# A change to a kernel

A Trainium2 kernel in Tile for eight cores. Each change is traced through the code before it is run; then its result is given, and at the end why.

## The inputs

From the reference program:

~~~python
kernel_name = 'mk_seq_preln_d2_jaxref_r8_e19150'
~~~

The reference program's inputs, by name, type and shape, before any split over the cores:

~~~text
L0_attn_x: bfloat16 [4, 1024, 128]
L0_attn_W_qkv: bfloat16 [384, 128]
L0_attn_W_out: bfloat16 [128, 128]
L0_ffn_w_freq_real: bfloat16 [128, 128]
L0_ffn_w_freq_imag: bfloat16 [128, 128]
L0_ffn_bias: bfloat16 [128]
L1_attn_Wq: bfloat16 [8, 8]
L1_attn_Wk: bfloat16 [8, 8]
L1_attn_Wv: bfloat16 [8, 8]
L1_attn_Wu: bfloat16 [128, 128]
L1_attn_bu: bfloat16 [128]
L1_ffn_wg1: bfloat16 [128, 32]
L1_ffn_bg1: bfloat16 [32]
L1_ffn_wg2: bfloat16 [32, 8]
L1_ffn_w_in: bfloat16 [8, 128, 256]
L1_ffn_w_out: bfloat16 [8, 256, 128]
~~~

## The kernel

This version passes the check below. Parts that the changes do not touch are left out, as marked.

~~~python
import ml_dtypes
import numpy as np
import concourse.bass as bass
from concourse import mybir
from concourse.libnrt import (
    PhysicalAddress,
    get_dma_mask_from_physical,
    logical_to_physical_core_id,
)
BF = mybir.dt.bfloat16
F32 = mybir.dt.float32
ACTF = mybir.ActivationFunctionType
ALU = mybir.AluOpType
AX = mybir.AxisListType
POOL = mybir.EngineType.Pool
EPS = 1e-5
NODE = 128
BIG = 3.3e38
SAFE = 1e30
def input_shard_spec():
    return {}
def _consts():
    p = np.arange(128)
    ident = np.eye(128, dtype=np.float32)
# ... lines 25 to 44 left out
def kernel(tc, ins, outs):
# ... lines 46 to 60 left out
    ):
        wide = tc.psum_pool(name="sps", bufs=3)
        sps = wide.__enter__()
        def keep(shape, dt, name):
            return kp.tile(shape, dt, name=name)
        xv = ins["L0_attn_x"].rearrange("b (m p two) d -> b two p m d", p=128, two=2)
        X = keep([128, 2, 4, 128], BF, "X")
# ... lines 68 to 70 left out
        def xload(src, m0, m1):
            side = par if src == 0 else 1 - par
            nc.sync.dma_start(
                out=X[:, src, m0:m1, :],
                in_=xv[bass.ds(bat, 1), bass.ds(side, 1), :, m0:m1, :].rearrange("b t p m d -> p (b t m) d"),
            )
# ... lines 77 to 110 left out
        ident = cb[:, 0:128]
# ... lines 112 to 118 left out
        G = [keep([128, 4, 2, 130 if m == 0 else 128], BF, f"G{m}") for m in range(4)]
        R = [keep([128, 128], BF, f"R{m}") for m in range(4)]
# ... lines 121 to 129 left out
        VP = [keep([128, 4, 4, 8, 2, 9], BF, f"VP{l}") for l in range(2)]
        PD = keep([128, 8, 384], BF, "PD")
        nc.gpsimd.memset(VP[0][:, 0].rearrange("p a b c d -> p (a b c d)"), 0.0)
        def v_ones(l, eng):
            for i in range(2):
                rows = slice(64 * i, 64 * i + 64)
                col = lambda k: VP[l][rows, :, :, :, k, 8].rearrange("p a b c -> p (a b c)")
                eng.memset(col(i), 1.0)
                eng.memset(col(1 - i), 0.0)
# ... lines 139 to 151 left out
        Mx = keep([128, 128], BF, "Mx")
        bd = keep([128, 3, 128], BF, "bd")
        KP = [[keep([128, 4, 2, 64], BF, f"KP{l}{m}") for m in range(4)] for l in range(2)]
        QM = [[keep([128, 8, 128], BF, f"QM{l}{m}") for m in range(4)] for l in range(2)]
        XT = [[keep([128, 4, 2, 32], BF, f"XT{l}{m}") for m in range(4)] for l in range(2)]
        XD = [[keep([128, 4, 2, 64], BF, f"XD{l}{m}") for m in range(4)] for l in range(2)]
        XS = [keep([128, 128], BF, f"XS{m}") for m in range(4)]
        XT3 = keep([128, 4, 128], BF, "XT3")
        OB = ops.tile([128, 512], F32, name="OB")
        O = OB[:, 0:288].rearrange("p (b h d) -> p b h d", b=2, h=16)
        X2 = [keep([128, 128], F32, f"x2b{m}") for m in range(4)]
        X3 = [keep([128, 128], F32, f"x3_{m}") for m in range(4)]
        GT = keep([128, 4, 8], F32, "GT")
        slow = [False]
        last_exp = [None]
        AUX = ops.tile([128, 512], F32, name="AUX")
        turn = [0]
        lane = [None]
        def view(ap, shape, dt):
            ap = ap[0 : shape[0], :]
            if dt == BF:
                ap = ap.bitcast(BF)
            ap = ap[:, 0 : int(np.prod(shape[1:]))]
            return ap if len(shape) == 2 else ap.rearrange("p (a b) -> p a b", b=shape[2])
        def ms1(shape, dt, name):
            if lane[0] is None:
                turn[0] ^= 1
            k = turn[0] if lane[0] is None else lane[0]
            return view(AUX[:, 256 + 128 * k : 384 + 128 * k], shape, dt)
        held = [False]
        def big(shape, dt, name):
            assert not held[0]
            held[0] = lane[0] is not None
            return view(AUX[:, 0:256], shape, dt)
        def give():
            held[0] = False
        def ln_stats(xs):
            n = len(xs)
            st = wp.tile([128, n, 6], F32, tag=f"st{n}", name="st")
            ag = wp.tile([128, n, 2], F32, tag=f"ag{n}", bufs=4, name="ag")
            for i, x in enumerate(xs):
                nc.vector.bn_stats(st[:, i, :], x)
            for i in range(n):
                nc.vector.bn_aggr(ag[:, i, :], st[:, i, :])
            ve = wp.tile([128, n], F32, tag=f"ve{n}", name="ve")
            nc.vector.tensor_scalar_add(ve[:], ag[:, :, 1], EPS)
            rs = wp.tile([128, n], F32, tag=f"rs{n}", bufs=4, name="rs")
            nc.gpsimd.tensor_tensor(rs[:], ve[:], nhalf[:, 0:n], ALU.pow)
            return ag, rs
        def ln_apply(xs, outs_, ag, rs):
            for i, (x, o) in enumerate(zip(xs, outs_)):
                nc.vector.tensor_scalar(
                    o, x, ag[:, i, 0:1], rs[:, i : i + 1], op0=ALU.subtract, op1=ALU.mult
                )
        def layernorm(xs, outs_):
            ln_apply(xs, outs_, *ln_stats(xs))
        def qk_mm(l, m, qp, kp_):
            xt = XT[l][m]
            wq, wk = [(wt if l == 0 else bd)[:, i, :] for i in range(2)]
            nc.tensor.matmul(
                qp.rearrange("p (a b) -> p a b", a=4), lhsT=wq, rhs=xt[:, :, 0, :], start=True, stop=True
            )
            nc.tensor.matmul(
                kp_, lhsT=wk, rhs=xt[:].rearrange("p a b c -> p (a b c)"), start=True, stop=True
            )
        def v_mm(l, m, tiles, pv):
            wv = (wt if l == 0 else bd)[:, 2, :]
            for k, i in enumerate(tiles):
                nc.tensor.matmul(
                    pv[:, k, :], lhsT=XD[l][m][:, i].rearrange("p a b -> p (a b)"), rhs=wv, start=True, stop=True
                )
        def x_dup(l, m):
            nc.gpsimd.tensor_copy(
                XD[l][m][:], XT[l][m][:].rearrange("p a s c -> p a (s c)").unsqueeze(2).broadcast_to([128, 4, 2, 64])
            )
        def q_copy(qp):
            qs = wp.tile([128, 128], BF, tag="qs", bufs=6, name="qs")
            nc.vector.tensor_copy(qs[:], qp)
            return qs
        def q_mask(l, m, qs, a, b, eng=None):
            (eng or nc.vector).tensor_tensor(
                QM[l][m][:, a:b, :], qs[:].unsqueeze(1).broadcast_to([128, b - a, 128]), hm[:, a:b, :], ALU.mult
            )
        def v_copy(l, m, i, pv):
            nc.vector.tensor_tensor(
                VP[l][:, m, i : i + 2, :, :, 0:8].rearrange("p a b c d -> p (a b) c d"),
                pv.rearrange("p a (b c d) -> p (a b) c d", c=2, d=8),
                halfm.unsqueeze(1).unsqueeze(3).broadcast_to([128, 16, 2, 8]), ALU.mult,
            )
        def k_copy(l, m, kk):
            nc.vector.tensor_tensor(
                KP[l][m][:], kk.rearrange("p (a c) -> p a c", a=4).unsqueeze(2).broadcast_to([128, 4, 2, 64]),
                oddm.unsqueeze(1).unsqueeze(3).broadcast_to([128, 4, 2, 64]), ALU.mult,
            )
        later = []
        def qkv(l, m, qk=None):
            mine = qk is None
            x_dup(l, m)
            if mine:
                while held[0]:
                    yield
                    yield
                qk = ms1([128, 128], F32, "qq"), big([128, 256], F32, "kk")
                qk_mm(l, m, *qk)
            yield
            qs = q_copy(qk[0])
            if (l, m) in ((0, 1), (1, 3)):
                q_mask(l, m, qs, 0, 4)
                q_mask(l, m, qs, 4, 8)
            else:
                for a in range(0, 8, 4):
                    later.append(((l, m), lambda a=a: q_mask(l, m, qs, a, a + 4, nc.gpsimd)))
            k_copy(l, m, qk[1])
            if mine:
                give()
            yield
            for i in range(0, 4, 2):
                while held[0]:
                    yield
                    yield
                pv = big([128, 2, 128], F32, "vv")
                v_mm(l, m, range(i, i + 2), pv)
                yield
                v_copy(l, m, i, pv)
                give()
                yield
        def x_norm(m, ag, rs, eng=None):
            xn = wp.tile([128, 2, 128], BF, tag="xn0", bufs=4, name="xn0")
            for s_ in range(2):
                (eng or nc.vector).tensor_scalar(
                    xn[:, s_, :], X[:, s_, m, :], ag[:, s_, 0:1], rs[:, s_ : s_ + 1], op0=ALU.subtract, op1=ALU.mult
                )
            return xn
        def x_transpose(tp, xn):
            for s in range(2):
                nc.tensor.transpose(tp[:, s, :], xn[:, s, :], ident)
        def x_copy(m, tp):
            nc.vector.tensor_copy(
                XT[0][m][:].rearrange("p a s c -> p s a c"), tp.rearrange("p s (a c) -> p s a c", a=4)
            )
# ... lines 292 to 295 left out
        def x_bn(m, s_):
            nc.vector.bn_stats(st0[:, m, s_, :], X[:, s_, m, :])
        def x_aggr(m):
            for s_ in range(2):
                nc.vector.bn_aggr(ag0[:, m, s_, :], st0[:, m, s_, :])
        def x_rstd(m0, m1):
            nc.vector.tensor_scalar_add(ve0[:, m0:m1, :], ag0[:, m0:m1, :, 1], EPS)
            for m in range(m0, m1):
                nc.gpsimd.tensor_tensor(rs0[:, m, :], ve0[:, m, :], nhalf[:, 0:2], ALU.pow)
        def prep0(m):
            xn = x_norm(m, ag0[:, m], rs0[:, m])
            yield
            tp = ms1([128, 2, 128], BF, "tpx")
            x_transpose(tp, xn)
            yield
            x_copy(m, tp)
            yield
            yield from qkv(0, m)
        def freq_weights():
            yield
            while held[0]:
                yield
                yield
            ab = big([128, 2, 128], F32, "ab")
            for i, terms in enumerate((((0, 0), (1, 1)), ((1, 0), (0, 2)))):
                n = 0
                for w_, c_ in terms:
                    for part_ in range(2):
                        nc.tensor.matmul(
                            ab[:, i, :], lhsT=wf[:, w_, :], rhs=cf[:, 2 * c_ + part_, :], start=n == 0, stop=n == 3
                        )
                        n += 1
            yield
            abs_ = keep([128, 2, 2, 128], BF, "abs_")
            nc.vector.tensor_copy(abs_[:, 0], ab)
            yield
            yield
            nc.vector.tensor_tensor(abs_[:, 1], ab, abs_[:, 0], ALU.subtract)
            give()
            yield
            yield
            yield
            mm = ms1([128, 128], F32, "mm")
            n = 0
            for i, c_ in ((0, 0), (1, 2)):
                for pa, pc in ((0, 0), (0, 1), (1, 0)):
                    nc.tensor.matmul(
                        mm, lhsT=abs_[:, pa, i, :], rhs=cf[:, 2 * c_ + pc, :], start=n == 0, stop=n == 5
                    )
                    n += 1
            yield
            nc.vector.tensor_scalar_mul(Mx[:], mm, 1.0 / 128)
            yield
        def bd_weights():
            t1s = keep([8, 3, 128], BF, "t1s")
            yield
            while held[0]:
                yield
                yield
            t = big([8, 2, 128], F32, "t1"), ms1([8, 1, 128], F32, "t1")
            for i in range(3):
                nc.tensor.matmul(t[i // 2][:, i % 2, :], lhsT=w8[:, i, :], rhs=rep8, start=True, stop=True)
            yield
            nc.vector.tensor_copy(t1s[:, 0:2, :], t[0])
            nc.vector.tensor_copy(t1s[:, 2:3, :], t[1])
            give()
            yield
            yield
            yield
            while held[0]:
                yield
                yield
            t = big([128, 2, 128], F32, "t2"), ms1([128, 1, 128], F32, "t2")
            for i in range(3):
                nc.tensor.matmul(t[i // 2][:, i % 2, :], lhsT=rep8, rhs=t1s[:, i, :], start=True, stop=True)
            yield
            for i in range(2):
                n = 2 - i
                nc.vector.tensor_tensor(
                    bd[:, 2 * i : 2 * i + n, :], t[i], blockm.unsqueeze(1).broadcast_to([128, n, 128]), ALU.mult
                )
            give()
            yield
        def transposed(src, dst):
            tp = ms1([128, 128], BF, "tp")
            nc.tensor.transpose(tp[:], src, ident)
            nc.vector.tensor_copy(dst, tp[:])
        def attn_out(o, w, res, dst, slot):
            r = wp.tile([128, 16], F32, tag="r", name="r")
            nc.vector.reciprocal(r[:], o[:, :, 8])
            on = wp.tile([128, 128], BF, tag="on", name="on")
            nc.vector.tensor_tensor(
                on[:].rearrange("p (h d) -> p h d", d=8), o[:, :, 0:8],
                r[:].unsqueeze(2).broadcast_to([128, 16, 8]), ALU.mult,
            )
            yield
            tp = ms1([128, 128], BF, "tp")
            nc.tensor.transpose(tp[:], on[:], ident)
            nc.vector.scalar_tensor_tensor(
                accs[:, slot, :], o[:, :, 8], 0.0, r[:], op0=ALU.max, op1=ALU.max
            )
            yield
            ont = wp.tile([128, 128], BF, tag="ont", name="ont")
            nc.vector.tensor_copy(ont[:], tp[:])
            yield
            pr = ms1([128, 128], F32, "pr")
            nc.tensor.matmul(pr[:], lhsT=ont[:], rhs=w, start=True, stop=True)
            yield
            nc.vector.tensor_tensor(dst, pr[:], res, ALU.add)
        def mid(m):
            x1 = wp.tile([128, 128], F32, tag="x1", name="x1")
            yield from attn_out(O[:, m % 2], wt[:, 3, :], X[:, 0, m, :], x1[:], m)
            ag, rs = ln_stats([x1[:]])
            x1b = wp.tile([128, 128], F32, tag="x1b", name="x1b")
            nc.gpsimd.tensor_tensor(x1b[:], x1[:], brow[:, 0, :], ALU.add)
            yield
            yield
            yield
            yield
            xn = wp.tile([128, 128], BF, tag="xn1", name="xn")
            ln_apply([x1[:]], [xn[:]], ag, rs)
            yield
            tp = ms1([128, 128], BF, "tp")
            nc.tensor.transpose(tp[:], xn[:], ident)
            yield
            xt = wp.tile([128, 128], BF, tag="xt1", name="xt")
            nc.vector.tensor_copy(xt[:], tp)
            yield
            pr = ms1([128, 128], F32, "pr")
            nc.tensor.matmul(pr[:], lhsT=xt[:], rhs=Mx[:], start=True, stop=True)
            yield
            x2 = wp.tile([128, 128], F32, tag="x2", name="x2")
            nc.vector.tensor_tensor(x2[:], pr[:], x1b[:], ALU.add)
            ag, rs = ln_stats([x2[:]])
            nc.gpsimd.tensor_tensor(X2[m][:], x2[:], brow[:, 1, :], ALU.add)
            yield
            yield
            yield
            yield
            xn2 = wp.tile([128, 128], BF, tag="xn1", name="xn2")
            ln_apply([x2[:]], [xn2[:]], ag, rs)
            yield
            tp = ms1([128, 128], BF, "tp")
            nc.tensor.transpose(tp[:], xn2[:], ident)
            yield
            nc.vector.tensor_copy(XS[m][:], tp[:])
            send(m, lambda r: R[m][:], XS[m][:], lambda r: r ^ 1)
            nc.gpsimd.tensor_copy(XT[1][m][:, :, 0, :], XS[m][:].rearrange("p (a c) -> p a c", a=4))
            for _ in range(6):
                yield
            nc.vector.tensor_copy(XT[1][m][:, :, 1, :], R[m][:].rearrange("p (a c) -> p a c", a=4))
            yield
            yield from qkv(1, m)
        def post(m):
            yield from attn_out(O[:, m % 2], wt[:, 4, :], X2[m][:], X3[m][:], 4 + m)
            ag, rs = ln_stats([X3[m][:]])
            yield
            yield
            yield
            yield
            xn = wp.tile([128, 128], BF, tag="xn1", name="xn")
            ln_apply([X3[m][:]], [xn[:]], ag, rs)
            yield
            tp = ms1([128, 128], BF, "tp")
            nc.tensor.transpose(tp[:], xn[:], ident)
            yield
            nc.vector.tensor_copy(XT3[:, m, :], tp[:])
            yield
        units = []
        for l in range(2):
            for m in range(4):
                for j in range(4 * m + 3):
                    units.append((l, m, j // 4, j % 4, max(0, j - 4 * m + 1)))
        NU = len(units)
        sp_of, p_of, sp_done = {}, {}, set()
        ready = {}
        gens = {}
        def scores(t):
            sp_done.add(t)
            l, m, mj, i, diag = units[t]
            g = gens.get((l, m))
            while g is not None and g not in over and g not in started:
                fill()
                part()
                part()
            while any(k == (l, m) for k, _ in later):
                later.pop(0)[1]()
            sp = sps.tile([128, 8, 128], F32, tag="sps", name="sp")
            if diag == 3:
                sp = sp[:].rearrange("p a b -> p (a b)")[:, 0:512].rearrange("p (a b) -> p a b", b=64)
                parts = [(0, 32, 32, 1, 0, 8), (32, 64, 96, 3, 0, 8)]
            elif diag == 2:
                parts = [(64 * c, 64 * c + 64, 64, 1 + c, 4 * k, 4 * k + 4) for k in range(2) for c in range(2)]
            else:
                parts = [(0, 128, 0, i, 4 * k, 4 * k + 4) for k in range(2)]
            for c0, c1, q0, i, a, b in parts:
                nc.tensor.matmul(
                    sp[:, a:b, c0:c1], lhsT=KP[l][mj][:, i].rearrange("p a b -> p (a b)"),
                    rhs=QM[l][m][:, a:b, q0 : q0 + c1 - c0], start=True, stop=True,
                )
            sp = sp if diag == 3 else sp[:]
            sp_of[t] = sp if diag < 2 else sp.rearrange("p a (b c) -> p a b c", b=2)
        def edge(diag):
            if diag == 2:
                return PD[:, :, 0:256].rearrange("p a (b c) -> p a b c", b=2)[:, :, :, 64:128]
            v = PD[:].rearrange("p a (b c) -> p a b c", c=32)
            return v[:, :, 1:12:10, :]
        def expo(t):
            l, m, mj, i, diag = units[t]
            scale = (8.0 if l == 0 else 128.0) ** -0.5
            if diag >= 2:
                p, dst = PD, edge(diag)
            else:
                p = pp.tile([128, 8, 128], BF, tag="p", name="p")
                dst = p[:]
            last_exp[0] = nc.scalar.activation(dst, sp_of.pop(t), ACTF.Exp, scale=scale)
            p_of[t] = p
        def masks(t):
            l, m, mj, i, diag = units[t]
            if diag == 0:
                return
            if diag == 3:
                v = edge(3)
                nc.vector.tensor_tensor(v, v, mk[:].unsqueeze(1).unsqueeze(1).broadcast_to([128, 8, 2, 32]), ALU.min)
            else:
                v = p_of[t][:, :, 0:32] if diag == 1 else PD[:, :, 192:224]
                nc.vector.tensor_tensor(v, v, mk[:].unsqueeze(1).broadcast_to([128, 8, 32]), ALU.min)
        def values(t):
            l, m, mj, i, diag = units[t]
            p = p_of.pop(t)
            wins = {2: ((128, 2),), 3: ((0, 1), (256, 3))}.get(diag, ((0, i),))
            for at, k in wins:
                for h in range(8):
                    nc.tensor.matmul(
                        O[:, m % 2, 2 * h : 2 * h + 2, :], lhsT=p[:, h, at : at + 128], rhs=VP[l][:, mj, k, h, :, :],
                        start=mj == 0 and i == 0 and h == 0 and diag < 2, stop=diag == 3 and k == 3 and h == 7,
                        skip_group_check=True,
                    )
            if diag == 3:
                ready[(l, m)] = True
        active = [None, None]
        started = set()
        over = []
        def fill():
            for i in range(2):
                if active[i] is None and queue and queue[0][0]():
                    active[i] = queue.pop(0)[1]
        def part():
            for i in range(2):
                if active[i] is not None:
                    lane[0] = i
                    try:
                        next(active[i])
                    except StopIteration:
                        over.append(active[i])
                        active[i] = None
            lane[0] = None
        def slot(t):
            if t < NU:
                expo(t)
            if t + 2 < NU and t + 2 not in sp_done:
                scores(t + 2)
            if 0 <= t - 1 < NU:
                masks(t - 1)
            fill()
            part()
            if later:
                later.pop(0)[1]()
            if 0 <= t - 2 < NU:
                values(t - 2)
            part()
        yes = lambda: True
        queue = []
        for m in range(2, 4):
            gens[(0, m)] = prep0(m)
        for m in range(4):
            gens[(1, m)] = mid(m)
        after = lambda l, m: (lambda: ready.get((l, m), False))
# ... lines 574 to 578 left out
        SPLIT = 4
        with tc.manual_schedule(engines=engines):
            T = [sps.tile([128, 2, 512], F32, tag="sps", name=f"T{i}") for i in range(3)]
# ... lines 582 to 584 left out
            def warm(n, cols=400):
                for _ in range(n):
                    nc.tensor.matmul(T[2][:, 1, 0:cols], lhsT=ident, rhs=cb[:, 0:cols], start=True, stop=True)
# ... lines 588 to 643 left out
            x_copy(1, tp1)
            gens[(0, 1)] = qkv(0, 1)
            next(gens[(0, 1)])
            scores(2)
            x_rstd(2, 4)
            next(gens[(0, 1)])
            lane[0] = None
            started.add(gens[(0, 1)])
            scores(3)
            lane[0] = 1
            active[1] = gens[(0, 1)]
            next(gens[(0, 1)])
            lane[0] = None
            for t in range(SPLIT):
                slot(t)
        with tc.collective(
            replica_groups=[list(range(8))],
            shared_outs=[t[:] for t in R + G],
            sems=9,
        ) as cc:
            def send(k, dst, src, to, local=False, last=()):
                sem = cc.sems[k]
                for arm in tc.SwitchCoreId([POOL], n=2 * NODE):
                    me = arm.logical % 8
                    base = arm.logical - me
                    phys = lambda r: logical_to_physical_core_id(base + r, arm.node_id_4, trn_type="TRN2")
                    target = to(me)
                    if target is not None:
                        pa = PhysicalAddress.from_phys(phys(target))
                        mask = get_dma_mask_from_physical(phys(me), phys(target))
                        cc.remote_dma(
                            dst(me), src, remote_sem=sem, pid=pa.pnc, routing_id=pa.rid, dma_engine_mask=mask,
                            local_sem=cc.sems[8] if local else None,
                        )
                        if last:
                            cc.wait_inc(
                                cc.sems[8], len(last) * mask.bit_count(), acquire_for_writing=list(last),
                                block_collective=True,
                            )
                    got = [r for r in range(8) if to(r) == me]
                    if got:
                        n = sum(get_dma_mask_from_physical(phys(r), phys(me)).bit_count() for r in got)
                        cc.wait_inc(sem, n, acquire=[dst(r) for r in got])
            bad = keep([128, 128], F32, "bad")
            bads = keep([128, 17], F32, "bads")
            def own_flag(first):
                n0, n1 = (0, 7) if first else (7, 8)
                dst = bad[:, 0:112] if first else bads[:, 0:16]
                nc.vector.tensor_scalar(
                    dst, accs[:, n0:n1, :].rearrange("p a b -> p (a b)"), SAFE, 1.0, op0=ALU.is_le, op1=ALU.subtract
                )
                if first:
                    nc.vector.tensor_reduce(bads[:, 16:17], bad[:, 0:112], AX.X, ALU.add)
            def own_count():
                with nc.allow_low_precision(reason="integer counts up to 128 are exact in bf16"):
                    nc.vector.tensor_reduce(G[0][:, 0, 0, 128:129], bads[:], AX.X, ALU.add)
            def all_flag():
                fs = wp.tile([128, 1], F32, tag="fl", name="fs")
                nc.vector.tensor_reduce(fs[:], G[0][:, :, :, 128].rearrange("p a b -> p (a b)"), AX.X, ALU.add)
                fb = wp.tile([128, 1], BF, tag="fb", name="fb")
                nc.vector.tensor_copy(fb[:], fs[:])
                pf = ms1([1, 1], F32, "pf")
                nc.tensor.matmul(pf[:], lhsT=fb[:], rhs=ones[:], start=True, stop=True)
                nc.vector.tensor_scalar(flag[:], pf[:], -0.5, None, op0=ALU.is_lt)
            def after_exp(inst):
                if slow[0]:
                    return
                tc.add_manual_dep(
                    inst.ins, last_exp[0].ins.name,
                    mybir.DependencyInfo(mybir.DependencyClass.NoSync, mybir.DependencyReason.DATA),
                    reason="tables",
                )
            def gates(m0, n, xt3, pg, pl):
                def small(name):
                    return wp.tile([128, n, 8], F32, tag=f"{name}{n}", name=name)
                lg, mx, z, th, den, ex, gm = [small(v) for v in ("lg", "mx", "z", "th", "den", "ex", "gm")]
                sm = wp.tile([128, n], F32, tag=f"sm{n}", name="sm")
                g1 = wp.tile([32 * n, 128], BF, tag=f"g1{n}", name="g1")
# ... lines 722 to 754 left out
            def gate_one(m, xt3, pg, pl):
                def small(name, w=8):
                    return wp.tile([128, w], F32, tag=f"{name}s", name=name)
                mx, th, den, ex, gm = [small(v) for v in ("mx", "th", "den", "ex", "gm")]
                neg, sm = small("neg", 1), small("sm", 1)
                g1 = wp.tile([32, 128], BF, tag="g1s", name="g1")
# ... lines 761 to 786 left out
            def tail():
                def steps(g, n):
                    for _ in range(n):
                        next(g)
                H = [sps.tile([128, 2, 512], F32, tag="sps", name=f"tail{i}") for i in range(3)]
# ... lines 792 to 795 left out
                def hidden(m, eg):
                    for k in range(8):
                        e, t = 4 * eg + k // 2, k % 2
                        nc.tensor.matmul(
                            place[m, eg][:, k // 4, 128 * (k % 4) : 128 * (k % 4) + 128],
                            lhsT=win[:, e, 128 * t : 128 * t + 128], rhs=XT3[:, m, :], start=True, stop=True,
                        )
                def gelu(m, eg):
                    hh[m, eg] = pp.tile([128, 8, 128], BF, tag="p", name="hh")
                    after_exp(
                        nc.scalar.activation(
                            hh[m, eg][:].rearrange("p a b -> p (a b)"), place[m, eg][:].rearrange("p a b -> p (a b)"), ACTF.Gelu
                        )
                    )
                def outs(m, eg, ks=range(4)):
                    po[m, eg] = ring[eg].rearrange("p (a b) -> p a b", a=4)
                    for k in ks:
                        for t in range(2):
                            nc.tensor.matmul(
                                (apart if (m, eg) == (3, 1) and k >= 1 else po[m, eg])[:, k, :],
                                lhsT=hh[m, eg][:, 2 * k + t, :], rhs=wout[:, 4 * eg + k, t, :],
                                start=t == 0, stop=t == 1, skip_group_check=True,
                            )
                def scaled(m, eg):
                    ww[m, eg] = wp.tile([128, 4, 128], BF, tag="wy", bufs=8, name="wy")
                    nc.vector.tensor_tensor(
                        ww[m, eg][:], po[m, eg],
                        GT[:, m, 4 * eg : 4 * eg + 4].unsqueeze(2).broadcast_to([128, 4, 128]), ALU.mult,
                    )
                def final(m):
                    return G[m][:, 0, 0, 0:128]
                def pool_sum(m):
                    a = wp.tile([128, 4, 128], BF, tag="pa", name="pa")
                    nc.vector.tensor_tensor(a[:], ww[m, 0][:], ww[m, 1][:], ALU.add)
                    b = wp.tile([128, 2, 128], BF, tag="pb", name="pb")
                    nc.gpsimd.tensor_tensor(b[:], a[:, 0:2, :], a[:, 2:4, :], ALU.add)
                    c = wp.tile([128, 128], F32, tag="pc", name="pc")
                    nc.gpsimd.tensor_tensor(c[:], b[:, 0, :], X3[m][:], ALU.add)
                    nc.gpsimd.tensor_tensor(final(m), b[:, 1, :], c[:], ALU.add)
                def total(m):
                    return H[0][:, 0, 0:128] if m == 3 else AUX[:, 0:128]
                def pe_sum(m, eg):
                    y = total(m)
                    for k in range(4):
                        nc.tensor.matmul(
                            y, lhsT=ident,
                            rhs=(ww[m, eg][:, k, :] if eg == 0 or m < 3 else ww[m, eg][1][:, k, :] if k < 3 else ww[m, eg][0][:, 0, :]),
                            start=eg == 0 and k == 0, stop=eg == 1 and k == 3, skip_group_check=True,
                        )
                def add(m):
                    y = total(m)
                    nc.vector.tensor_tensor(final(m), y, X3[m][:], ALU.add)
                def scaled_split(m, eg):
                    halves = [wp.tile([128, 1 + 2 * i, 128], BF, tag=f"wz{i}", bufs=1, name="wz") for i in range(2)]
                    for k in range(1, 4):
                        nc.scalar.activation(
                            halves[1][:, k - 1, :], apart[:, k, :], ACTF.Copy, scale=GT[:, m, 4 * eg + k : 4 * eg + k + 1]
                        )
                    nc.vector.tensor_scalar(
                        halves[0][:, 0, :], po[m, eg][:, 0, :], GT[:, m, 4 * eg : 4 * eg + 1], None, op0=ALU.mult
                    )
                    ww[m, eg] = halves
# ... lines 858 to 869 left out
                st = wp.tile([128, 6], F32, tag="st3", name="st3")
                ag = wp.tile([128, 2], F32, tag="ag3", name="ag3")
                ve = wp.tile([128, 1], F32, tag="ve3", name="ve3")
                rs = wp.tile([128, 1], F32, tag="rs3", name="rs3")
                p3 = attn_out(O[:, 1], wt[:, 4, :], X2[3][:], X3[3][:], 7)
                next(p3)
                steps(g012, 2)
                next(p3)
                steps(g012, 1)
                next(p3)
                steps(g012, 1)
                outs(0, 0, range(2))
# ... lines 882 to 904 left out
                xn = wp.tile([128, 128], BF, tag="xn1", name="xn3")
# ... lines 906 to 953 left out
            def moe(sps, m, xt3, x3, last):
                po = None
                for eg in range(2):
                    hp = sps.tile([128, 8, 128], F32, tag="sps", name="hp")
# ... lines 958 to 960 left out
                    hh = pp.tile([128, 8, 128], BF, tag="p", name="hh")
                    after_exp(nc.scalar.activation(hh[:], hp[:], ACTF.Gelu))
                    if po is None:
                        po = sps.tile([128, 8, 128], F32, tag="sps", name="po")
# ... lines 965 to 970 left out
                    w = wp.tile([128, 4, 128], BF, tag="wy", bufs=8, name="wy")
# ... lines 972 to 994 left out
            def recompute():
# ... lines 996 to 998 left out
                BM = keep([128, 1920], BF, "BM")
                XI = keep([128, 8, 128], BF, "XI")
                XB = keep([128, 8, 128], F32, "XB")
                QS = keep([128, 8, 128], BF, "QS")
                KS = keep([128, 8, 128], BF, "KS")
                VS = keep([128, 8, 128], BF, "VS")
                S = keep([128, 1024], F32, "S")
                P = keep([128, 8, 128], BF, "P")
                PT = keep([128, 8, 128], BF, "PT")
                ON = keep([128, 128], BF, "ON")
                nc.sync.dma_start(out=BM[:], in_=bm_d[:, :])
                with tc.For_i(0, 4, 1) as b:
# ... lines 1011 to 1015 left out
                    for l in range(2):
                        wq, wk, wv = [(wt if l == 0 else bd)[:, i, :] for i in range(3)]
                        scale = (8.0 if l == 0 else 128.0) ** -0.5
                        with tc.For_i(0, 8, 1) as c:
                            at = (slice(None), bass.ds(c, 1), slice(None))
                            xn = wp.tile([128, 128], BF, tag="xn1", name="sxn")
                            layernorm([XB[at].rearrange("p a d -> p (a d)")], [xn[:]])
                            xt = wp.tile([128, 128], BF, tag="xt1", name="sxt")
                            transposed(xn[:], xt[:])
                            kq = sps.tile([128, 3, 128], F32, tag="sps", name="skq")
# ... lines 1026 to 1030 left out
                        with tc.For_i(0, 8, 1) as c:
                            at = (slice(None), bass.ds(c, 1), slice(None))
                            with tc.For_i(0, 16, 1) as h:
                                qm = wp.tile([128, 128], BF, tag="sqm", name="sqm")
# ... lines 1035 to 1038 left out
                                sp = sps.tile([128, 1024], F32, tag="sps", name="ssp")
# ... lines 1040 to 1045 left out
                                mx = wp.tile([128, 1], F32, tag="smx", name="smx")
                                nc.vector.tensor_reduce(mx[:], S[:], AX.X, ALU.max)
                                nc.vector.tensor_scalar_mul(mx[:], mx[:], -scale)
                                den = wp.tile([128, 1], F32, tag="sden", name="sden")
# ... lines 1050 to 1052 left out
                                tp = sps.tile([128, 8, 128], BF, tag="sps", name="stp")
# ... lines 1054 to 1064 left out
                            ont = wp.tile([128, 128], BF, tag="ont", name="sont")
# ... lines 1066 to 1068 left out
                            x = wp.tile([128, 128], F32, tag="x2", name="sx")
# ... lines 1070 to 1072 left out
                            xn = wp.tile([128, 128], BF, tag="xn1", name="sxn")
                            layernorm([x[:]], [xn[:]])
                            xt = wp.tile([128, 128], BF, tag="xt1", name="sxt")
# ... lines 1076 to 1081 left out
                            else:
# ... lines 1083 to 1085 left out
                                y = wp.tile([128, 128], BF, tag="sy", name="sy")
# ... lines 1087 to 1094 left out
            with tc.manual_schedule(engines=engines):
# ... lines 1096 to 1099 left out
                while any(active) or queue:
                    fill()
                    part()
                    part()
                tail()
        unsafe = nc.values_load(flag[0:1, 0:1], min_val=0, max_val=1)
        with tc.If(unsafe == 1, preferred_fallthrough_block=False):
            recompute()
~~~

## The check

Each version is built for the chip and then run in the instruction-level simulator with its race detector on. The run must end, and the outputs must be finite and agree with the reference within bounds. A version can fail by a data race, a semaphore race, a deadlock, NaN or inf, wrong values, a read of memory that it has not written, or a refusal by the build. The simulator fills memory that was never written with NaN and refuses most reads of bytes that still belong to an earlier tile. Tile gives a tile its slot at its first write; tiles of one tag take their slots in the order in which the code first writes them, while other ready work may be reordered; a deadlock over slots is found when the kernel is built. The race detector takes semaphore waits and drains, with what follows from them, as order. Queue order serves between TensorE's matmuls and transposes, except in the row-tile case below; on another engine it does not order a compute instruction's write after an earlier compute instruction's read, whatever the distance. It also counts as data races, when nothing orders them, two engines on one PSUM bank and 32-partition quadrant, reads included; two matmuls from different row tiles of one tiling mode into one bank and quadrant; and two Pool instructions in which different Q7 cores both read or both write the same 16 partitions, the cores being counted from each operand's start partition. A wait on an engine's compute instruction covers its earlier compute instructions. Most reads of SBUF or PSUM bytes last written under another tensor's name are refused, padding included.

## Change 1, to the kernel above

~~~diff
--- before.py
+++ after.py
@@ -205,6 +205,10 @@
                 )
         def layernorm(xs, outs_):
             ln_apply(xs, outs_, *ln_stats(xs))
+        def on_dve(ns, aux=False, ob=False, pool=0):
+            return dict(on="D", ns=ns, aux=aux, ob=ob, pool=pool, big=False, dup=False)
+        def on_pe(ns, big=False, dup=False, pool=0):
+            return dict(on="P", ns=ns, aux=True, ob=False, pool=pool, big=big, dup=dup)
         def qk_mm(l, m, qp, kp_):
             xt = XT[l][m]
             wq, wk = [(wt if l == 0 else bd)[:, i, :] for i in range(2)]
@@ -244,37 +248,29 @@
                 oddm.unsqueeze(1).unsqueeze(3).broadcast_to([128, 4, 2, 64]), ALU.mult,
             )
         later = []
-        def qkv(l, m, qk=None):
-            mine = qk is None
+        def qkv(l, m):
+            yield on_pe(200, big=True, pool=600)
             x_dup(l, m)
-            if mine:
-                while held[0]:
-                    yield
-                    yield
-                qk = ms1([128, 128], F32, "qq"), big([128, 256], F32, "kk")
-                qk_mm(l, m, *qk)
-            yield
+            qk = ms1([128, 128], F32, "qq"), big([128, 256], F32, "kk")
+            qk_mm(l, m, *qk)
+            dve = (l, m) in ((0, 1), (1, 3))
+            yield on_dve(1470 if dve else 800, aux=True)
             qs = q_copy(qk[0])
-            if (l, m) in ((0, 1), (1, 3)):
+            if dve:
                 q_mask(l, m, qs, 0, 4)
                 q_mask(l, m, qs, 4, 8)
             else:
-                for a in range(0, 8, 4):
-                    later.append(((l, m), lambda a=a: q_mask(l, m, qs, a, a + 4, nc.gpsimd)))
+                for a in range(0, 8, 2):
+                    later.append(((l, m), lambda a=a: q_mask(l, m, qs, a, a + 2, nc.gpsimd)))
             k_copy(l, m, qk[1])
-            if mine:
-                give()
-            yield
+            give()
             for i in range(0, 4, 2):
-                while held[0]:
-                    yield
-                    yield
+                yield on_pe(132, big=True, dup=True)
                 pv = big([128, 2, 128], F32, "vv")
                 v_mm(l, m, range(i, i + 2), pv)
-                yield
+                yield on_dve(335, aux=True)
                 v_copy(l, m, i, pv)
                 give()
-                yield
         def x_norm(m, ag, rs, eng=None):
             xn = wp.tile([128, 2, 128], BF, tag="xn0", bufs=4, name="xn0")
             for s_ in range(2):
@@ -303,19 +299,16 @@
             for m in range(m0, m1):
                 nc.gpsimd.tensor_tensor(rs0[:, m, :], ve0[:, m, :], nhalf[:, 0:2], ALU.pow)
         def prep0(m):
+            yield on_dve(446)
             xn = x_norm(m, ag0[:, m], rs0[:, m])
-            yield
+            yield on_pe(132)
             tp = ms1([128, 2, 128], BF, "tpx")
             x_transpose(tp, xn)
-            yield
+            yield on_dve(200, aux=True)
             x_copy(m, tp)
-            yield
             yield from qkv(0, m)
         def freq_weights():
-            yield
-            while held[0]:
-                yield
-                yield
+            yield on_pe(530, big=True)
             ab = big([128, 2, 128], F32, "ab")
             for i, terms in enumerate((((0, 0), (1, 1)), ((1, 0), (0, 2)))):
                 n = 0
@@ -325,16 +318,13 @@
                             ab[:, i, :], lhsT=wf[:, w_, :], rhs=cf[:, 2 * c_ + part_, :], start=n == 0, stop=n == 3
                         )
                         n += 1
-            yield
+            yield on_dve(335, aux=True)
             abs_ = keep([128, 2, 2, 128], BF, "abs_")
             nc.vector.tensor_copy(abs_[:, 0], ab)
-            yield
-            yield
+            yield on_dve(335, aux=True)
             nc.vector.tensor_tensor(abs_[:, 1], ab, abs_[:, 0], ALU.subtract)
             give()
-            yield
-            yield
-            yield
+            yield on_pe(400)
             mm = ms1([128, 128], F32, "mm")
             n = 0
             for i, c_ in ((0, 0), (1, 2)):
@@ -343,44 +333,35 @@
                         mm, lhsT=abs_[:, pa, i, :], rhs=cf[:, 2 * c_ + pc, :], start=n == 0, stop=n == 5
                     )
                     n += 1
-            yield
+            yield on_dve(200, aux=True)
             nc.vector.tensor_scalar_mul(Mx[:], mm, 1.0 / 128)
-            yield
         def bd_weights():
             t1s = keep([8, 3, 128], BF, "t1s")
-            yield
-            while held[0]:
-                yield
-                yield
+            yield on_pe(200, big=True)
             t = big([8, 2, 128], F32, "t1"), ms1([8, 1, 128], F32, "t1")
             for i in range(3):
                 nc.tensor.matmul(t[i // 2][:, i % 2, :], lhsT=w8[:, i, :], rhs=rep8, start=True, stop=True)
-            yield
+            yield on_dve(535, aux=True)
             nc.vector.tensor_copy(t1s[:, 0:2, :], t[0])
             nc.vector.tensor_copy(t1s[:, 2:3, :], t[1])
             give()
-            yield
-            yield
-            yield
-            while held[0]:
-                yield
-                yield
+            yield on_pe(200, big=True)
             t = big([128, 2, 128], F32, "t2"), ms1([128, 1, 128], F32, "t2")
             for i in range(3):
                 nc.tensor.matmul(t[i // 2][:, i % 2, :], lhsT=rep8, rhs=t1s[:, i, :], start=True, stop=True)
-            yield
+            yield on_dve(535, aux=True)
             for i in range(2):
                 n = 2 - i
                 nc.vector.tensor_tensor(
                     bd[:, 2 * i : 2 * i + n, :], t[i], blockm.unsqueeze(1).broadcast_to([128, n, 128]), ALU.mult
                 )
             give()
-            yield
         def transposed(src, dst):
             tp = ms1([128, 128], BF, "tp")
             nc.tensor.transpose(tp[:], src, ident)
             nc.vector.tensor_copy(dst, tp[:])
         def attn_out(o, w, res, dst, slot):
+            yield on_dve(460, ob=True)
             r = wp.tile([128, 16], F32, tag="r", name="r")
             nc.vector.reciprocal(r[:], o[:, :, 8])
             on = wp.tile([128, 128], BF, tag="on", name="on")
@@ -388,19 +369,19 @@
                 on[:].rearrange("p (h d) -> p h d", d=8), o[:, :, 0:8],
                 r[:].unsqueeze(2).broadcast_to([128, 16, 8]), ALU.mult,
             )
-            yield
-            tp = ms1([128, 128], BF, "tp")
-            nc.tensor.transpose(tp[:], on[:], ident)
             nc.vector.scalar_tensor_tensor(
                 accs[:, slot, :], o[:, :, 8], 0.0, r[:], op0=ALU.max, op1=ALU.max
             )
-            yield
+            yield on_pe(66)
+            tp = ms1([128, 128], BF, "tp")
+            nc.tensor.transpose(tp[:], on[:], ident)
+            yield on_dve(131, aux=True)
             ont = wp.tile([128, 128], BF, tag="ont", name="ont")
             nc.vector.tensor_copy(ont[:], tp[:])
-            yield
+            yield on_pe(66)
             pr = ms1([128, 128], F32, "pr")
             nc.tensor.matmul(pr[:], lhsT=ont[:], rhs=w, start=True, stop=True)
-            yield
+            yield on_dve(700 if slot < 7 else 200, aux=True, pool=550)
             nc.vector.tensor_tensor(dst, pr[:], res, ALU.add)
         def mid(m):
             x1 = wp.tile([128, 128], F32, tag="x1", name="x1")
@@ -408,59 +389,47 @@
             ag, rs = ln_stats([x1[:]])
             x1b = wp.tile([128, 128], F32, tag="x1b", name="x1b")
             nc.gpsimd.tensor_tensor(x1b[:], x1[:], brow[:, 0, :], ALU.add)
-            yield
-            yield
-            yield
-            yield
+            yield on_dve(256)
             xn = wp.tile([128, 128], BF, tag="xn1", name="xn")
             ln_apply([x1[:]], [xn[:]], ag, rs)
-            yield
+            yield on_pe(66)
             tp = ms1([128, 128], BF, "tp")
             nc.tensor.transpose(tp[:], xn[:], ident)
-            yield
+            yield on_dve(131, aux=True)
             xt = wp.tile([128, 128], BF, tag="xt1", name="xt")
             nc.vector.tensor_copy(xt[:], tp)
-            yield
+            yield on_pe(66)
             pr = ms1([128, 128], F32, "pr")
             nc.tensor.matmul(pr[:], lhsT=xt[:], rhs=Mx[:], start=True, stop=True)
-            yield
+            yield on_dve(700, aux=True, pool=550)
             x2 = wp.tile([128, 128], F32, tag="x2", name="x2")
             nc.vector.tensor_tensor(x2[:], pr[:], x1b[:], ALU.add)
             ag, rs = ln_stats([x2[:]])
             nc.gpsimd.tensor_tensor(X2[m][:], x2[:], brow[:, 1, :], ALU.add)
-            yield
-            yield
-            yield
-            yield
+            yield on_dve(256)
             xn2 = wp.tile([128, 128], BF, tag="xn1", name="xn2")
             ln_apply([x2[:]], [xn2[:]], ag, rs)
-            yield
+            yield on_pe(66)
             tp = ms1([128, 128], BF, "tp")
             nc.tensor.transpose(tp[:], xn2[:], ident)
-            yield
+            yield on_dve(131, aux=True, pool=2800)
             nc.vector.tensor_copy(XS[m][:], tp[:])
             send(m, lambda r: R[m][:], XS[m][:], lambda r: r ^ 1)
             nc.gpsimd.tensor_copy(XT[1][m][:, :, 0, :], XS[m][:].rearrange("p (a c) -> p a c", a=4))
-            for _ in range(6):
-                yield
+            yield on_dve(130)
             nc.vector.tensor_copy(XT[1][m][:, :, 1, :], R[m][:].rearrange("p (a c) -> p a c", a=4))
-            yield
             yield from qkv(1, m)
         def post(m):
             yield from attn_out(O[:, m % 2], wt[:, 4, :], X2[m][:], X3[m][:], 4 + m)
             ag, rs = ln_stats([X3[m][:]])
-            yield
-            yield
-            yield
-            yield
+            yield on_dve(256)
             xn = wp.tile([128, 128], BF, tag="xn1", name="xn")
             ln_apply([X3[m][:]], [xn[:]], ag, rs)
-            yield
+            yield on_pe(66)
             tp = ms1([128, 128], BF, "tp")
             nc.tensor.transpose(tp[:], xn[:], ident)
-            yield
+            yield on_dve(131, aux=True)
             nc.vector.tensor_copy(XT3[:, m, :], tp[:])
-            yield
         units = []
         for l in range(2):
             for m in range(4):
@@ -476,8 +445,7 @@
             g = gens.get((l, m))
             while g is not None and g not in over and g not in started:
                 fill()
-                part()
-                part()
+                force()
             while any(k == (l, m) for k, _ in later):
                 later.pop(0)[1]()
             sp = sps.tile([128, 8, 128], F32, tag="sps", name="sp")
@@ -536,34 +504,107 @@
         active = [None, None]
         started = set()
         over = []
+        step_of, at = {}, {}
+        clk = dict(P=2250.0, D=2500.0, G=2400.0)
+        aux_r, aux_w, ob_r = [0.0], [0.0], [0.0]
+        e_end, s_end, m_end = {}, {}, {}
+        length = lambda t: 478.0 if units[t][4] == 3 else 904.0
+        def take(g, i, now):
+            active[i] = g
+            at[g] = now
+            if g not in step_of:
+                step_of[g] = next(g)
         def fill():
             for i in range(2):
                 if active[i] is None and queue and queue[0][0]():
-                    active[i] = queue.pop(0)[1]
-        def part():
+                    take(queue.pop(0)[1], i, clk["P"] + 190)
+        def begin(i):
+            g = active[i]
+            w = step_of[g]
+            start = max(clk[w["on"]], at[g])
+            if w["aux"]:
+                start = max(start, aux_r[0] + 170 if w["on"] == "P" else aux_w[0] + 190)
+            if w["dup"]:
+                start = max(start, clk["G"] + 100)
+            return start
+        def step(i):
+            g = active[i]
+            w = step_of[g]
+            end = begin(i) + w["ns"]
+            clk[w["on"]] = end
+            if w["on"] == "P":
+                aux_w[0] = end
+                at[g] = end + 190
+                if w["pool"]:
+                    clk["G"] = max(clk["G"], end - w["ns"]) + w["pool"]
+            else:
+                if w["aux"]:
+                    aux_r[0] = end
+                if w["ob"]:
+                    ob_r[0] = end
+                at[g] = end + 170
+                if w["pool"] > 2000:
+                    at[g] += w["pool"]
+                elif w["pool"]:
+                    clk["G"] = max(clk["G"], end + 100) + w["pool"]
+                    at[g] = clk["G"] + 100
+                    clk["G"] += 380
+            lane[0] = i
+            try:
+                step_of[g] = next(g)
+            except StopIteration:
+                over.append(g)
+                active[i] = None
+            lane[0] = None
+        def blocked(i):
+            return active[i] is None or (step_of[active[i]]["big"] and held[0])
+        def force():
             for i in range(2):
-                if active[i] is not None:
-                    lane[0] = i
-                    try:
-                        next(active[i])
-                    except StopIteration:
-                        over.append(active[i])
-                        active[i] = None
-            lane[0] = None
+                if not blocked(i):
+                    step(i)
+        def run(t, last):
+            end = e_end.get(t, max(clk.values()))
+            while True:
+                fill()
+                ok = []
+                for i in range(2):
+                    if blocked(i):
+                        continue
+                    w = step_of[active[i]]
+                    start = begin(i)
+                    if w["on"] == "D":
+                        good = start <= end
+                    elif last:
+                        good = start + w["ns"] <= end + 220
+                    else:
+                        good = start <= clk["P"] + 60 and start + w["ns"] <= end + 220
+                    if good:
+                        ok.append((start, i))
+                if not ok:
+                    return
+                step(min(ok)[1])
         def slot(t):
             if t < NU:
                 expo(t)
+                e_end[t] = max(e_end.get(t - 1, 0.0), s_end.get(t, 0.0) + 200) + length(t)
             if t + 2 < NU and t + 2 not in sp_done:
                 scores(t + 2)
+                clk["P"] = max(clk["P"], e_end[t - 1] + 170) + 530
+                s_end[t + 2] = clk["P"]
             if 0 <= t - 1 < NU:
                 masks(t - 1)
-            fill()
-            part()
-            if later:
-                later.pop(0)[1]()
+                if units[t - 1][4]:
+                    clk["D"] = max(clk["D"], e_end[t - 1] + 150) + (335 if units[t - 1][4] == 3 else 200)
+                    m_end[t - 1] = clk["D"]
+            run(t, False)
             if 0 <= t - 2 < NU:
                 values(t - 2)
-            part()
+                start = max(clk["P"], ob_r[0] + 170, m_end.get(t - 2, e_end[t - 2]) + 170)
+                clk["P"] = start + (370 if units[t - 2][4] == 3 else 185)
+            run(t, True)
+            while later and clk["G"] <= e_end.get(t, clk["G"]):
+                later.pop(0)[1]()
+                clk["G"] = max(clk["G"], clk["D"]) + 600
         yes = lambda: True
         queue = []
         for m in range(2, 4):
@@ -644,16 +685,15 @@
             x_copy(1, tp1)
             gens[(0, 1)] = qkv(0, 1)
             next(gens[(0, 1)])
+            next(gens[(0, 1)])
             scores(2)
             x_rstd(2, 4)
-            next(gens[(0, 1)])
+            step_of[gens[(0, 1)]] = next(gens[(0, 1)])
             lane[0] = None
             started.add(gens[(0, 1)])
             scores(3)
-            lane[0] = 1
-            active[1] = gens[(0, 1)]
-            next(gens[(0, 1)])
-            lane[0] = None
+            s_end[2], s_end[3] = 800.0, 2250.0
+            take(gens[(0, 1)], 1, 2700.0)
             for t in range(SPLIT):
                 slot(t)
         with tc.collective(
@@ -872,6 +912,7 @@
                 ve = wp.tile([128, 1], F32, tag="ve3", name="ve3")
                 rs = wp.tile([128, 1], F32, tag="rs3", name="rs3")
                 p3 = attn_out(O[:, 1], wt[:, 4, :], X2[3][:], X3[3][:], 7)
+                next(p3)
                 next(p3)
                 steps(g012, 2)
                 next(p3)
@@ -1099,8 +1140,7 @@
                         own_flag(True)
                 while any(active) or queue:
                     fill()
-                    part()
-                    part()
+                    force()
                 tail()
         unsafe = nc.values_load(flag[0:1, 0:1], min_val=0, max_val=1)
         with tc.If(unsafe == 1, preferred_fallthrough_block=False):
~~~

### Trace

1. Hunks in order.
   - `on_dve`/`on_pe` return plain dicts describing the next step.
   - `qkv` loses `qk`, and its Pool masks become four pieces of two head pairs each, writing `QM`.
   - `prep0`, `freq_weights`, `bd_weights`, `attn_out`, `mid` and `post` yield those dicts before each step (buffers AUX, OB, `Mx`, `bd`, `accs`, `XT`).
   - `scores` uses `force()`.
   - `part` is replaced by a clock model (`take`, `begin`, `step`, `run`), and `slot` calls `run` twice.
   - The preamble advances `qkv(0,1)` with one more `next` before `scores(2)` and one fewer after `scores(3)`. `tail` gives `p3` one more `next`. The drain loop uses `force`.
   - No semaphore, pool, tag or tile shape changes.

2. `qkv` preamble. The first `next` only yields. The second does `x_dup` and `qk_mm`. The third does `q_copy`, both masks, `k_copy` and `give()`, and yields the first `v` step, which is stored in `step_of`. `take` finds it there and does not advance again. `scores(3)` sees `g in started`. The old signature took `qk`; a call using it would be in an omitted line. The printed call is `qkv(0, 1)`.

3. Can `big` meet its assertion? `blocked` refuses a step with `big` while `held[0]`. After a `big` step the same generator's next steps are DVE steps ending in `give()`: `qkv` one, `freq_weights` two, `bd_weights` one each. So a holder is never blocked, and `force` always moves one lane. Closed by `step_of[active[i]]["big"] and held[0]`.

4. AUX. Lane k owns columns 256+128k to 384+128k, and `big` owns 0 to 256. Each step reads what its own lane wrote before the lane writes again. The accumulating groups of `ab` (four matmuls) and `mm` (six) each sit inside one step, so no other start flag falls inside them. The Trainium skill's PSUM page says a first matmul clears the bank's bits and not its data, so finished neighbours keep their values. PE against DVE on the bank is ordered by Tile, since AUX is one tile.

5. Emission order matters most, because program order decides what a read sees. `scores` completes a generator before its unit, except the started `(0,1)`. Are its `VP[0]` tiles copied before use? Units: m=0 is 0..2, m=1 is 3..9, m=2 is 10..20, m=3 is 21..35. Unit 7 (tile 0) has its values at slot 9, unit 8 (tile 2) at slot 10.

6. The clocks, assuming `prep0(2)` heads the queue (that line is left out). `e_end`: 1104, 2008, 2486, 3390, 4294, 5198, 6102, 7006, 7910. P after `scores`: 2780 (slot 2), 3585, 4300, 5332, 6047, 6962.
   - Lane 1's first `v` step loses a tie at slot 4 and is blocked by `big` from slot 6.
   - At slot 8 `scores(10)` forces. Five rounds finish `prep0(2)`, and lane 1 reaches its second `v_mm`, due on DVE at 10740.
   - Slot 9 ends at 8388, so nothing is emitted, but `values(7)` needs only tile 0.
   - At slot 10 `e_end` = 11080+200+904 = 12184, so the copy is emitted in `run(t, False)`, before `values(8)`.
   
   It closes, by one call.

7. Does `freq_weights`, `on_pe(530, big=True)`, ever count as good? After `scores`, P is at least `e_end[t-1]+700`. With no stall the limit is `e_end[t-1]+904+220`, and 1230 exceeds 1124. With a stall, `e_end[t]` is `s_end[t]+1104` while P is already at least `s_end[t]+1060`, so 1590 exceeds 1324. Slots 0 and 1 also fail (2780 against 2228). So in the main run only `force` starts this step.

8. Consequence for `Mx`: `mid(0)` reads `rhs=Mx[:]`. If `freq_weights` is taken before the force at slot 8, that loop runs its five steps alongside `prep0(2)`'s ten, and `Mx` is written before `mid(0)` reads it. If it is taken only after that force, `mid(0)` could reach its matmul first. The queue lines that fix this are left out, so the question stays open as a risk.

9. O reuse. `mid(0)` is ready at slot 4, and `values(10)` overwrites `O[:, 0]` at slot 12. With a lane free at slot 10, `at` = 12510+190 = 12700. At slot 11 `end` is 13088, so the DVE read is emitted before slot 12. A longer queue in front would be later; again the order is omitted. `mid(3)` is ready at slot 37 with reuse at slot 41. In steady state the take is at `e_end[t-1]+1260` or a little more, so the read is emitted in slot 38 if a lane is free. `post(0)` is ready at 40 with reuse at 48. No printed guard holds `values` back, so this rests on the model.

10. `send` exists only inside the collective. `mid(0)` needs `ready[(0,0)]`, set at slot 4 = `SPLIT`, so it cannot run in the first schedule. `XT[1][m][:, :, 1, :]` reads `R[m]` after the `wait_inc` issued in the preceding step.

11. `later`: masks still queued are flushed by `scores` through `k == (l, m)`. Only (0,2), (0,3) and layer 1 use it, and `qs` has 6 buffers with at most a few outstanding. The Pool operands of two head pairs keep all partitions at start 0, so each core stays on its own 16 partitions.

12. Tags `x1`, `x1b`, `x2`, `xn1`, `on`, `ont`: two lanes hold at most one live tile each, and both lanes already carried mids. The `wp` depth is in omitted lines.

13. `attn_out` now writes `accs` before the transpose; the operands are unchanged. `tail`'s extra `next` matches the one added yield, so the printed later steps keep their work. `at` in `recompute` and in `values` is local and does not disturb the new dict.

14. Weighing. AUX use, the held protocol, `send` and the counts close. The riskiest accesses are the `VP[0]` tile 2 read, closed by `run(t, False)` before `values(t - 2)`, and the `Mx` and O orders, which hang on omitted queue lines. A failure there would be an unwritten `Mx` or a late O read. Nothing printed shows a certain fault, so a pass is forecast with moderate confidence.

Verdict before the run: it passes the check (chance of passing: 60 in 100).

### Result

The version read memory that it had not written, or went out of bounds.

~~~text
concourse.bass_interp.WorkerFailure: Worker process crashed during simulation: 1 (exit code 1), 2 (exit code 1), 3 (exit code 1), 4 (exit code 1), 5 (exit code 1), 6 (exit code 1), 7 (exit code 1), 8 (exit code 1)
Worker 1 raised RuntimeError: Attempt to read data for sbuf tensor Mx_200 (id: 41) accessed memory that's uninitialized
(The other workers' errors are in this exception's `raised`, and on stderr.)
~~~

## Trying a fix

Steps 7 and 8 of the trace found this fault. All workers name the sbuf tensor `Mx_200` (id 41); step 8's `rhs=Mx[:]` in `mid(0)` likely is that read, emitted while the 530 ns step of `freq_weights` that step 7 shows never counts as good was still waiting.

~~~diff
--- before.py
+++ after.py
@@ -180,4 +180,6 @@
             return view(AUX[:, 256 + 128 * k : 384 + 128 * k], shape, dt)
         held = [False]
+        made = set()
+        o_read = set()
         def big(shape, dt, name):
             assert not held[0]
@@ -208,6 +210,6 @@
         def on_dve(ns, aux=False, ob=False, pool=0):
             return dict(on="D", ns=ns, aux=aux, ob=ob, pool=pool, big=False, dup=False)
-        def on_pe(ns, big=False, dup=False, pool=0):
-            return dict(on="P", ns=ns, aux=True, ob=False, pool=pool, big=big, dup=dup)
+        def on_pe(ns, big=False, dup=False, pool=0, need=None):
+            return dict(on="P", ns=ns, aux=True, ob=False, pool=pool, big=big, dup=dup, need=need)
         def qk_mm(l, m, qp, kp_):
             xt = XT[l][m]
@@ -250,5 +252,5 @@
         later = []
         def qkv(l, m):
-            yield on_pe(200, big=True, pool=600)
+            yield on_pe(200, big=True, pool=600, need="bd" if l == 1 else None)
             x_dup(l, m)
             qk = ms1([128, 128], F32, "qq"), big([128, 256], F32, "kk")
@@ -309,7 +311,9 @@
             yield from qkv(0, m)
         def freq_weights():
-            yield on_pe(530, big=True)
+            yield on_pe(265, big=True)
             ab = big([128, 2, 128], F32, "ab")
             for i, terms in enumerate((((0, 0), (1, 1)), ((1, 0), (0, 2)))):
+                if i:
+                    yield on_pe(265)
                 n = 0
                 for w_, c_ in terms:
@@ -336,4 +340,5 @@
             yield on_dve(200, aux=True)
             nc.vector.tensor_scalar_mul(Mx[:], mm, 1.0 / 128)
+            made.add("Mx")
         def bd_weights():
             t1s = keep([8, 3, 128], BF, "t1s")
@@ -357,4 +362,5 @@
                 )
             give()
+            made.add("bd")
         def transposed(src, dst):
             tp = ms1([128, 128], BF, "tp")
@@ -373,4 +379,5 @@
                 accs[:, slot, :], o[:, :, 8], 0.0, r[:], op0=ALU.max, op1=ALU.max
             )
+            o_read.add(slot)
             yield on_pe(66)
             tp = ms1([128, 128], BF, "tp")
@@ -399,5 +406,5 @@
             xt = wp.tile([128, 128], BF, tag="xt1", name="xt")
             nc.vector.tensor_copy(xt[:], tp)
-            yield on_pe(66)
+            yield on_pe(66, need="Mx")
             pr = ms1([128, 128], F32, "pr")
             nc.tensor.matmul(pr[:], lhsT=xt[:], rhs=Mx[:], start=True, stop=True)
@@ -558,5 +565,9 @@
             lane[0] = None
         def blocked(i):
-            return active[i] is None or (step_of[active[i]]["big"] and held[0])
+            if active[i] is None:
+                return True
+            w = step_of[active[i]]
+            need = w.get("need")
+            return (w["big"] and held[0]) or (need is not None and need not in made)
         def force():
             for i in range(2):
@@ -599,4 +610,8 @@
             run(t, False)
             if 0 <= t - 2 < NU:
+                u = 4 * units[t - 2][0] + units[t - 2][1]
+                while u >= 2 and u - 2 not in o_read:
+                    fill()
+                    force()
                 values(t - 2)
                 start = max(clk["P"], ob_r[0] + 170, m_end.get(t - 2, e_end[t - 2]) + 170)
@@ -728,4 +743,8 @@
             bads = keep([128, 17], F32, "bads")
             def own_flag(first):
+                fill()
+                while first and any(active) and not set(range(7)) <= o_read:
+                    force()
+                    fill()
                 n0, n1 = (0, 7) if first else (7, 8)
                 dst = bad[:, 0:112] if first else bads[:, 0:16]
~~~

The `Mx` and `bd` matmuls are now emitted only after their writers, and two 265 ns steps fit the 424 ns left without a stall. `slot`, ahead of `values`, and `own_flag` now force pending reads of `O` and writes of `accs`. Two lanes blocked together would loop forever, but that needs a `mid` queued before a weights generator, which the earlier order likely excludes. The left-out queue lines and other orders that rest on the clocks remain the risk. Chance of passing: 77 in 100.

The patched version passed the check.

The run confirms that the patched version passes, not which hunk was needed; it was not run on a chip. The need on `Mx` cures the fault. The `bd`, `O` and `own_flag` hunks add order that no run showed missing, and `own_flag` rests on left-out calls. Forced steps skip the admission test of `run`, though `step` still updates the clocks. The left-out queue lines decide whether two waiting lanes can block each other; this run ended. Each 265 ns step alone fits the 424 ns; the two together, 530 ns, do not. "All workers name" is false: only Worker 1's error is printed. "Found this fault" says too much of steps 7 and 8: step 8 only left it open as a risk.

## Why change 1 failed

The rule comes from the code and the message: the write of `Mx` must be emitted before the read, and nothing printed enforced it. The old `part()` advanced both lanes: `Mx` was written on the ninth `next` where no hold delayed it, and `mid` read it on the twelfth.

A chip would be harmed too: the matmul is emitted before the only write, so it multiplies whatever `Mx` held.

The trace in hindsight. Step 8 went wrong. Step 7 had found that only `force` starts `freq_weights` in the regular slots, yet step 8 closed with "the question stays open as a risk" and step 14 forecast a pass. It left the matter to the queue order instead of looking for a line that stops `mid`. Apart from an empty lane, the `blocked` of change 1 tests only `big` and `held[0]`.

Its safe branch also conflicts with step 6, where `prep0(2)` and `qkv(0, 1)` hold both lanes through the force at slot 8; `freq_weights` could not then be taken before it.

Smaller slips: `prep0` has nine steps, not ten, and step 7's bound omits the slots from 70, where `scores` is no longer called. Step 11 counts all of layer 1 as users of `later`, but (1, 3) masks on the Vector engine.

Step 9 rightly found no guard on O. The patched version adds one, `u - 2 not in o_read`; no run shows a failure there.

To carry over. When fixed alternation of generators is replaced by a cost-based scheduler, check for each value passed between generators that a guard, or an emission order that holds whatever the clocks say, puts the write before the read, and test the longest producer step against the admission limit.
